# Fused row transpose and dt/B/C projection through one packed weight tile, with the row and gate work moved earlier in the TensorE and ScalarE cycles

A Trainium2 kernel in raw Bass, reviewed for correctness before it was run.

## The reference

~~~python
import numpy as np
import jax
import jax.numpy as jnp
def _softmax(x, axis=-1):
    return jax.nn.softmax(x, axis=axis)
def _gelu(x):
    return jax.nn.gelu(x, approximate=True)
def _silu(x):
    return jax.nn.silu(x)
def _sigmoid(x):
    return jax.nn.sigmoid(x)
def _layernorm(x, axis=-1, eps=1e-05):
    m = jnp.mean(x, axis=axis, keepdims=True)
    v = jnp.var(x, axis=axis, keepdims=True)
    return (x - m) / jnp.sqrt(v + eps)
def _scatter_add(tgt, idx, src, axis=0):
    return tgt.at[idx].add(src)
def _segment_sum(src, seg, n):
    return jax.ops.segment_sum(src, seg, n)
kernel_name = 'mk_conv_preact_d2_conv_nchw1024_r4_456f6f'
def setup_inputs(seed: int=0):
    np.random.seed(seed)
    _w = jnp.asarray
    def _rec_inputs():
        import jax
        import jax.numpy as jnp
        _gk = jax.random.key(seed)
        x = -7.109e-05 + 0.9999 * jax.random.normal(jax.random.fold_in(_gk, 1), (16, 256, 32, 32), jnp.float32)
        return x
    x = _rec_inputs()
    def _L0_conv_setup():
        import jax, jax.numpy as jnp
        import numpy as np
        key = jax.random.key(seed)
        ks = jax.random.split(key, 7)
        B, C, H, W = (16, 256, 32, 32)
        E, R = (8, 16)
        return {'x': jax.random.normal(ks[0], (B, C, H, W), dtype=jnp.float32), 'W1': jax.random.normal(ks[1], (E, R, C), dtype=jnp.float32) * 0.03, 'b1': jax.random.normal(ks[2], (E, R), dtype=jnp.float32) * 0.01, 'W2': jax.random.normal(ks[3], (E, C, R), dtype=jnp.float32) * 0.03, 'b2': jax.random.normal(ks[4], (E, C), dtype=jnp.float32) * 0.01, 'Wg': jax.random.normal(ks[5], (E, C), dtype=jnp.float32) * 0.03, 'bg': jax.random.normal(ks[6], (E,), dtype=jnp.float32) * 0.01}
    _L0_conv_all = _L0_conv_setup()
    _L0_conv_in = {k: v for k, v in _L0_conv_all.items() if k in ('W1', 'b1', 'W2', 'b2', 'Wg', 'bg')}
    del _L0_conv_all
    def _L1_conv_setup():
        import jax, jax.numpy as jnp
        import numpy as np
        from jax import lax
        C1 = 256
        C2 = 256
        D_STATE = 8
        HEADS = 2
        D_INNER = 256
        D_HEAD = D_INNER // HEADS
        def _mobius_perm(mobius, H, W):
            ys, xs = jnp.meshgrid(jnp.linspace(-1.0, 1.0, H), jnp.linspace(-1.0, 1.0, W), indexing='ij')
            z = (xs + 1j * ys).reshape(-1).astype(jnp.complex64)
            perms = []
            for h in range(mobius.shape[0]):
                a, b, c, d = (mobius[h, 0], mobius[h, 1], mobius[h, 2], mobius[h, 3])
                s = jnp.sqrt(jnp.clip(jnp.abs(a * d - b * c), 0.001))
                a, b, c, d = (a / s, b / s, c / s, d / s)
                w = (a * z + b) / (c * z + d + 1e-06)
                score = jnp.real(w) + 1.3 * jnp.imag(w)
                perms.append(jnp.argsort(score))
            return jnp.stack(perms, 0)
        def _gather_last(v, idx):
            return jnp.take_along_axis(v, jnp.broadcast_to(idx, v.shape[:-1] + (idx.shape[-1],)), axis=-1)
        def _selective_scan(x, dt, A, Bt, Ct, D):
            Bsz, Hh, Dh, N = x.shape
            S = A.shape[-1]
            dA = jnp.exp(dt[:, :, None, :] * A[None, :, :, None])
            dB = dt[:, :, None, :] * Bt
            def step(h, inp):
                dA_t, dB_t, x_t, C_t = inp
                h = dA_t[:, :, None, :] * h + dB_t[:, :, None, :] * x_t[..., None]
                y_t = jnp.einsum('bhds,bhs->bhd', h, C_t)
                return (h, y_t)
            h0 = jnp.zeros((Bsz, Hh, Dh, S), x.dtype)
            inputs = (jnp.moveaxis(dA, -1, 0), jnp.moveaxis(dB, -1, 0), jnp.moveaxis(x, -1, 0), jnp.moveaxis(Ct, -1, 0))
            _, ys = lax.scan(step, h0, inputs)
            return jnp.moveaxis(ys, 0, -1) + D[None, :, None, None] * x
        key = jax.random.key(seed)
        ks = jax.random.split(key, 8)
        S = D_STATE
        x = jax.random.normal(ks[0], (8, C1, 32, 32), jnp.float32)
        in_proj_w = jax.random.normal(ks[1], (3 * D_INNER, C1), jnp.float32) / np.sqrt(C1)
        in_proj_b = jnp.zeros((3 * D_INNER,), jnp.float32)
        dw_w = jax.random.normal(ks[2], (D_INNER, 1, 3), jnp.float32) / np.sqrt(3.0)
        dw_b = jnp.zeros((D_INNER,), jnp.float32)
        dbc_w = jax.random.normal(ks[3], (HEADS * (1 + 2 * S), D_INNER), jnp.float32) / np.sqrt(D_INNER)
        dbc_b = jnp.zeros((HEADS * (1 + 2 * S),), jnp.float32)
        A_log = jnp.log(jnp.tile(jnp.arange(1, S + 1, dtype=jnp.float32), (HEADS, 1)))
        Dparam = jnp.ones((HEADS,), jnp.float32)
        mobius = jnp.tile(jnp.array([[1.0, 0.0, 0.0, 1.0]], jnp.float32), (HEADS, 1)) + 0.05 * jax.random.normal(ks[4], (HEADS, 4), jnp.float32)
        out_proj_w = jax.random.normal(ks[5], (C2, D_INNER), jnp.float32) / np.sqrt(D_INNER)
        out_proj_b = jnp.zeros((C2,), jnp.float32)
        return dict(x=x, in_proj_w=in_proj_w, in_proj_b=in_proj_b, dw_w=dw_w, dw_b=dw_b, dbc_w=dbc_w, dbc_b=dbc_b, A_log=A_log, Dparam=Dparam, mobius=mobius, out_proj_w=out_proj_w, out_proj_b=out_proj_b)
    _L1_conv_all = _L1_conv_setup()
    _L1_conv_in = {k: v for k, v in _L1_conv_all.items() if k in ('in_proj_w', 'in_proj_b', 'dw_w', 'dw_b', 'dbc_w', 'dbc_b', 'A_log', 'Dparam', 'mobius', 'out_proj_w', 'out_proj_b')}
    del _L1_conv_all
    return {'x': x, 'L0_conv_W1': _L0_conv_in['W1'], 'L0_conv_b1': _L0_conv_in['b1'], 'L0_conv_W2': _L0_conv_in['W2'], 'L0_conv_b2': _L0_conv_in['b2'], 'L0_conv_Wg': _L0_conv_in['Wg'], 'L0_conv_bg': _L0_conv_in['bg'], 'L1_conv_in_proj_w': _L1_conv_in['in_proj_w'], 'L1_conv_in_proj_b': _L1_conv_in['in_proj_b'], 'L1_conv_dw_w': _L1_conv_in['dw_w'], 'L1_conv_dw_b': _L1_conv_in['dw_b'], 'L1_conv_dbc_w': _L1_conv_in['dbc_w'], 'L1_conv_dbc_b': _L1_conv_in['dbc_b'], 'L1_conv_A_log': _L1_conv_in['A_log'], 'L1_conv_Dparam': _L1_conv_in['Dparam'], 'L1_conv_mobius': _L1_conv_in['mobius'], 'L1_conv_out_proj_w': _L1_conv_in['out_proj_w'], 'L1_conv_out_proj_b': _L1_conv_in['out_proj_b']}
def reference(x, L0_conv_W1, L0_conv_b1, L0_conv_W2, L0_conv_b2, L0_conv_Wg, L0_conv_bg, L1_conv_in_proj_w, L1_conv_in_proj_b, L1_conv_dw_w, L1_conv_dw_b, L1_conv_dbc_w, L1_conv_dbc_b, L1_conv_A_log, L1_conv_Dparam, L1_conv_mobius, L1_conv_out_proj_w, L1_conv_out_proj_b):
    import jax
    import jax.numpy as jnp
    def _L0_conv_ref(x, W1, b1, W2, b2, Wg, bg):
        import jax, jax.numpy as jnp
        import numpy as np
        y = jnp.mean(x, axis=(2, 3))
        gate = jax.nn.softmax(y @ Wg.T + bg, axis=1)
        h = jax.nn.relu(jnp.einsum('bc,erc->ber', y, W1) + b1)
        s = jnp.einsum('ber,ecr->bec', h, W2) + b2
        scale = jax.nn.sigmoid(jnp.einsum('bec,be->bc', s, gate))
        return x * scale[:, :, None, None]
    def _L1_conv_ref(x, in_proj_w, in_proj_b, dw_w, dw_b, dbc_w, dbc_b, A_log, Dparam, mobius, out_proj_w, out_proj_b):
        import jax, jax.numpy as jnp
        import numpy as np
        from jax import lax
        C1 = 256
        C2 = 256
        D_STATE = 8
        HEADS = 2
        D_INNER = 256
        D_HEAD = D_INNER // HEADS
        def _mobius_perm(mobius, H, W):
            ys, xs = jnp.meshgrid(jnp.linspace(-1.0, 1.0, H), jnp.linspace(-1.0, 1.0, W), indexing='ij')
            z = (xs + 1j * ys).reshape(-1).astype(jnp.complex64)
            perms = []
            for h in range(mobius.shape[0]):
                a, b, c, d = (mobius[h, 0], mobius[h, 1], mobius[h, 2], mobius[h, 3])
                s = jnp.sqrt(jnp.clip(jnp.abs(a * d - b * c), 0.001))
                a, b, c, d = (a / s, b / s, c / s, d / s)
                w = (a * z + b) / (c * z + d + 1e-06)
                score = jnp.real(w) + 1.3 * jnp.imag(w)
                perms.append(jnp.argsort(score))
            return jnp.stack(perms, 0)
        def _gather_last(v, idx):
            return jnp.take_along_axis(v, jnp.broadcast_to(idx, v.shape[:-1] + (idx.shape[-1],)), axis=-1)
        def _selective_scan(x, dt, A, Bt, Ct, D):
            Bsz, Hh, Dh, N = x.shape
            S = A.shape[-1]
            dA = jnp.exp(dt[:, :, None, :] * A[None, :, :, None])
            dB = dt[:, :, None, :] * Bt
            def step(h, inp):
                dA_t, dB_t, x_t, C_t = inp
                h = dA_t[:, :, None, :] * h + dB_t[:, :, None, :] * x_t[..., None]
                y_t = jnp.einsum('bhds,bhs->bhd', h, C_t)
                return (h, y_t)
            h0 = jnp.zeros((Bsz, Hh, Dh, S), x.dtype)
            inputs = (jnp.moveaxis(dA, -1, 0), jnp.moveaxis(dB, -1, 0), jnp.moveaxis(x, -1, 0), jnp.moveaxis(Ct, -1, 0))
            _, ys = lax.scan(step, h0, inputs)
            return jnp.moveaxis(ys, 0, -1) + D[None, :, None, None] * x
        Bsz, _, H, W = x.shape
        N = H * W
        heads, S = A_log.shape
        d_inner = dw_w.shape[0]
        d_head = d_inner // heads
        xz = jax.nn.silu(jnp.einsum('oc,bchw->bohw', in_proj_w, x) + in_proj_b[None, :, None, None])
        x_ssm, res, gate = jnp.split(xz, 3, axis=1)
        xf = x_ssm.reshape(Bsz, d_inner, N)
        xf = lax.conv_general_dilated(xf, dw_w, (1,), [(1, 1)], dimension_numbers=('NCH', 'OIH', 'NCH'), feature_group_count=d_inner) + dw_b[None, :, None]
        xf = jax.nn.silu(xf)
        x_h = xf.reshape(Bsz, heads, d_head, N)
        perm = _mobius_perm(mobius, H, W)
        x_h = _gather_last(x_h, perm[None, :, None, :])
        dbc = (jnp.einsum('oc,bcn->bon', dbc_w, xf) + dbc_b[None, :, None]).reshape(Bsz, heads, 1 + 2 * S, N)
        dt = jax.nn.softplus(dbc[:, :, 0])
        B_t = dbc[:, :, 1:1 + S]
        C_t = dbc[:, :, 1 + S:]
        dt = _gather_last(dt, perm[None, :, :])
        B_t = _gather_last(B_t, perm[None, :, None, :])
        C_t = _gather_last(C_t, perm[None, :, None, :])
        A = -jnp.exp(A_log)
        y_h = _selective_scan(x_h, dt, A, B_t, C_t, Dparam)
        inv = jnp.argsort(perm, axis=-1)
        y_h = _gather_last(y_h, inv[None, :, None, :])
        y = y_h.reshape(Bsz, d_inner, H, W)
        y = y * jax.nn.silu(gate) + res
        return jax.nn.silu(jnp.einsum('oc,bchw->bohw', out_proj_w, y) + out_proj_b[None, :, None, None])
    def _gn(v, G=32, eps=1e-05):
        B_, C_, H_, W_ = v.shape
        g = v.reshape(B_, G, C_ // G, H_, W_)
        m = jnp.mean(g, axis=(2, 3, 4), keepdims=True)
        s = jnp.var(g, axis=(2, 3, 4), keepdims=True)
        return ((g - m) / jnp.sqrt(s + eps)).reshape(v.shape)
    def _ln_c(v, eps=1e-06):
        m = jnp.mean(v, axis=1, keepdims=True)
        s = jnp.var(v, axis=1, keepdims=True)
        return (v - m) / jnp.sqrt(s + eps)
    def _ln_t(v, eps=1e-05):
        m = jnp.mean(v, axis=-1, keepdims=True)
        s = jnp.var(v, axis=-1, keepdims=True)
        return (v - m) / jnp.sqrt(s + eps)
    def _to_tokens(v):
        B_, C_, H_, W_ = v.shape
        return v.reshape(B_, C_, H_ * W_).transpose(0, 2, 1)
    def _from_tokens(t, like):
        B_, C_, H_, W_ = like.shape
        return t.transpose(0, 2, 1).reshape(B_, C_, H_, W_)
    x = x + _L0_conv_ref(_gn(x), L0_conv_W1, L0_conv_b1, L0_conv_W2, L0_conv_b2, L0_conv_Wg, L0_conv_bg)
    x = x + _L1_conv_ref(_gn(x), L1_conv_in_proj_w, L1_conv_in_proj_b, L1_conv_dw_w, L1_conv_dw_b, L1_conv_dbc_w, L1_conv_dbc_b, L1_conv_A_log, L1_conv_Dparam, L1_conv_mobius, L1_conv_out_proj_w, L1_conv_out_proj_b)
    return x
_drawn_inputs = setup_inputs
def setup_inputs(seed=0):
    import zlib
    import numpy as np
    out = dict(_drawn_inputs(seed))
    spreads = {'L1_conv_in_proj_b': (0.0, 0.311),
     'L1_conv_dw_b': (0.0, 0.8),
     'L1_conv_dbc_b': (0.0, 0.8),
     'L1_conv_Dparam': (1.0, 0.6),
     'L1_conv_out_proj_b': (0.0, 0.1)}
    factors = {'L0_conv_W1': 64.0,
     'L0_conv_b1': 64.0,
     'L0_conv_W2': 64.0,
     'L0_conv_b2': 64.0,
     'L0_conv_Wg': 64.0,
     'L0_conv_bg': 64.0,
     'L1_conv_A_log': 8.0,
     'L1_conv_mobius': 8.0}
    for name, (base, spread) in spreads.items():
        noise = np.random.default_rng([zlib.crc32(name.encode()), seed]).standard_normal(out[name].shape)
        drawn = base * np.exp(spread * noise) if base else spread * noise
        out[name] = jnp.asarray(drawn.astype(out[name].dtype))
    for name, factor in factors.items():
        out[name] = (out[name] * factor).astype(out[name].dtype)
    return out
~~~

## The kernel before

This version passed the check below.

Parts that the change does not touch are left out, as marked.

~~~python
import numpy as np
from contextlib import ExitStack
import concourse.bass as bass
from concourse import mybir
F32 = mybir.dt.float32
U32 = mybir.dt.uint32
ALU = mybir.AluOpType
ACT = mybir.ActivationFunctionType
AX = mybir.AxisListType
P = 128
B, C, IMG = 16, 256, 32
N = IMG * IMG
CT = C // P
H, S = 2, 8
E, R = 8, 16
NB = 2
PH = B // NB
NT = N // P
L = 16
CPT = P // L
NC = N // L
K1 = 1 + 2 * S
ROW = NB * (P + K1)
Q = NB * NT
HALF = 512
EPS = 1e-5
SEG, CUM, TOT = 0, Q * L, Q * L + Q
EEW = TOT + Q * CPT
CONST_WIDTHS = dict(ident=P, after=P, upto=P, ones=P, fromstart=L, chunk=CPT, causal=P, diag=L, gridcol=2 * NT,
                    group=P, before=P, notbefore=P)
SETUP_ONLY = ("group", "before", "notbefore")
CONST_AT = {}
# ... lines 33 to 36 left out
SETUP_W = sum(CONST_WIDTHS[_name] for _name in SETUP_ONLY)
CONST_W = _at - SETUP_W
PRM_P, PRM_S, PRM_B, PRM_BIAS, PRM_W = 0, 2, 4, 6, 12
def constants():
# ... lines 41 to 44 left out
    part = dict(
# ... lines 46 to 49 left out
        gridcol=np.concatenate([gx.reshape(NT, P).T, gy.reshape(NT, P).T], 1))
    table = np.concatenate([part[k].astype(np.float32) for k in CONST_WIDTHS], 1)
    return np.ascontiguousarray(table)
def build(nc, x_d, w1g_d, b1g_d, w2_d, b2_d, inw_d, inb_d, dww_d, dwb_d, dbcw_d, dbcb_d, alog_d,
          dpar_d, mob_d, outw_d, outb_d, const_d, out_d):
    with ExitStack() as ctx:
        def sb(name, width, dt=F32):
            return ctx.enter_context(nc.sbuf_tensor(name, [P, width], dt))
        def sem(name):
            return ctx.enter_context(nc.semaphore(name))
        def v(tensor, off, *dims, parts=P, p0=0):
            width = tensor.shape[1]
            assert off + sum(step * (count - 1) for step, count in dims) < width
            return bass.AP(tensor, p0 * width + off, [[width, parts]] + [list(d) for d in dims])
        xt_d = nc.dram_tensor("xt_scratch", [H * N, ROW], F32)
        yt_d = nc.dram_tensor("yt_scratch", [H * N, NB * P], F32)
        cd_d = nc.dram_tensor("cd_scratch", [H * N, S * NB], F32)
        CH = 4
        XB = 3
        cst = sb("cst", CONST_W)
        inw = sb("inw", CT * 3 * C)
        outw = sb("outw", CT * C)
        dbcw = sb("dbcw", CT * H * K1)
        small = sb("small", 96)
        xb = [sb(f"xb{par}", NB * CT * N) for par in range(XB)]
        xs = sb("xs", CT * (N + 2))
        xf = [sb(f"xf{b}", CT * N) for b in range(NB)]
        stage = sb("stage", NT * H * ROW)
        xp = sb("xp", H * NT * ROW)
        crow = sb("crow", H * NT * L * S * NB)
        big = sb("big", S * EEW + S * Q * L)
        mblk = sb("mblk", Q * P)
        bblk = sb("bblk", Q * CPT * S)
        cblk = sb("cblk", Q * CPT * S)
        m16 = sb("m16", Q * L)
        rseg = sb("rseg", H * Q * L)
        rtot = sb("rtot", H * Q * CPT)
        dts = sb("dts", 8 * H * Q)
        bc8 = sb("bc8", 3 * Q * S)
        hs = sb("hs", NB * (NC + 1) * S)
        ch = sb("ch", CH * 2 * P)
        gt = sb("gt", NB * CT * N)
        rs = sb("rs", NB * CT * N)
        prm = sb("prm", B * PRM_W)
        pcur = sb("pcur", XB * NB * PRM_W)
        idx = sb("idx", H * NT, U32)
        W_OFF = S * EEW
        A_SUM, A_SQ = 400, 400 + B
        INB, DWW, DWB, OUTB, DBCB, ANEG, DPAR, MOB = 0, 6, 12, 14, 16, 50, 66, 68
        pj = [ctx.enter_context(nc.psum_tensor(f"pj{i}", [P, HALF], F32)) for i in range(4)]
        tp = [ctx.enter_context(nc.psum_tensor(f"tp{i}", [P, HALF], F32)) for i in range(2)]
        sg = ctx.enter_context(nc.psum_tensor("sg", [P, HALF], F32))
        st = ctx.enter_context(nc.psum_tensor("st", [P, HALF], F32))
        def const(name, *dims, off=0, parts=P):
            width = CONST_WIDTHS[name]
            table, at = (ch, CONST_AT[name] - CONST_W) if name in SETUP_ONLY else (cst, CONST_AT[name])
            return v(table, at + off, *(dims or ((1, width),)), parts=parts)
        grid_in = sem("grid_in")
        weights_in = sem("weights_in")
        x_in = [[sem(f"x_in{par}{b}") for b in range(NB)] for par in range(XB)]
        out_stored = [[sem(f"out_stored{par}{b}") for b in range(NB)] for par in range(XB)]
        rows_scattered = sem("rows_scattered")
        x_rows_in = sem("x_rows_in")
        dbc_rows_in = sem("dbc_rows_in")
        c_stored = sem("c_stored")
# ... lines 115 to 157 left out
        A_U, R_U, G_U, E_U, O_U = NB * 4, H * NB * 2, NB * 4, NB * 4, NB * 4
        X_U, T_U, Y_U = NB * NT, H * NB * NT // 2, NB * H * 2
        AHEAD = 2
        BIAS_TILES = NT // 2
        BIAS_U = 1 + NT // BIAS_TILES
# ... lines 163 to 174 left out
        LOADS = [(k + XB) % PH for k in range(PH)]
        seen = [0] * XB
        PARKED = []
# ... lines 178 to 189 left out
        def _(sp):
            def bcast(src, n):
                return bass.AP(src.tensor, 0, [[0, P], [1, n]])
            def load_x(i, par, b):
                at = i * NB + b
                sp.dma_start(v(xb[par], b * CT * N, (CT * N, 1), (N, CT), (1, N)), x_dram[:, at:at + 1]).then_inc(x_in[par][b], 16)
            def load_for_statistics(k):
                i, par, _ = PARKED[k]
                if k >= XB:
                    sp.wait_ge(stats_done, k - XB + 1)
                    sp.wait_ge(stats_done_a, k - XB + 1)
                for b in range(NB):
                    load_x(i, par, b)
            sp.dma_start(cst[:, :], const_d[:, 0:CONST_W]).then_inc(grid_in, 16)
            sp.dma_start(v(ch, 0, (1, SETUP_W)), const_d[:, CONST_W:CONST_W + SETUP_W]).then_inc(grid_in, 16)
            sp.dma_start(v(small, MOB, (1, 8)), bcast(mob_d, 8)).then_inc(grid_in, 16)
            load_for_statistics(0)
            sp.dma_start(v(small, ANEG, (1, 16)), bcast(alog_d, 16)).then_inc(weights_in, 16)
            sp.dma_start(v(small, DPAR, (1, 2)), bcast(dpar_d, 2)).then_inc(weights_in, 16)
            sp.dma_start(v(small, DBCB, (1, H * K1)), bcast(dbcb_d, H * K1)).then_inc(weights_in, 16)
            sp.dma_start(v(small, INB, (1, 6)), inb_d).then_inc(weights_in, 16)
            sp.dma_start(v(small, DWW, (1, 6)), dww_d).then_inc(weights_in, 16)
            sp.dma_start(v(small, DWB, (1, 2)), dwb_d).then_inc(weights_in, 16)
            sp.dma_start(v(small, OUTB, (1, 2)), outb_d).then_inc(weights_in, 16)
            load_for_statistics(1)
            sp.dma_start(v(inw, 0, (3 * C, CT), (1, 3 * C)), inw_d).then_inc(weights_in, 16)
            sp.dma_start(v(outw, 0, (C, CT), (1, C)), outw_d).then_inc(weights_in, 16)
            sp.dma_start(v(dbcw, 0, (H * K1, CT), (1, H * K1)), dbcw_d).then_inc(weights_in, 16)
            sp.dma_start(v(xp, 0, (136, CT), (1, 136)), w1g_d).then_inc(weights_in, 16)
            sp.dma_start(v(xp, 272, (1, 136), parts=1), b1g_d).then_inc(weights_in, 16)
            sp.dma_start(v(xp, 408, (1, C)), w2_d).then_inc(weights_in, 16)
            sp.dma_start(v(xp, 664, (1, C), parts=E), b2_d).then_inc(weights_in, 16)
            for k in range(2, PH):
                load_for_statistics(k)
            def store_c(i):
                sp.wait_ge(rows_scattered, 256 * (i + 1))
                sp.dma_start(bass.AP(cd_d, 0, [[S * NB, P], [P * S * NB, H * NT], [1, S * NB]]),
                             bass.AP(xt_d, NB * (P + 1 + S), [[ROW, P], [P * ROW, H * NT], [1, S * NB]])).then_inc(c_stored, 16)
            def load_rows(i):
                if first(i):
                    sp.wait_ge(params_ready, 1)
                else:
                    sp.wait_ge(ch_used, T_U * i)
                for off, width, loaded in ((NB * P, NB * K1, dbc_rows_in), (0, NB * P, x_rows_in)):
                    sp.dma_start(v(xp, off, (ROW, H * NT), (1, width)),
                                 bass.AP(xt_d, off, [[ROW, P], [P * ROW, H * NT], [1, width]])).then_inc(loaded, 16)
            def load_c(i):
                sp.wait_ge(c_stored, 16 * (i + 1))
# ... lines 238 to 247 left out
            def store_out(i, b):
                sp.wait_ge(out_ready, (i * NB + b + 1) * CT)
                at = i * NB + b
                sp.dma_start(out_dram[:, at:at + 1], v(xb[i % XB], b * CT * N, (CT * N, 1), (N, CT), (1, N))).then_inc(out_stored[i % XB][b], 16)
            def cycle(i):
                if 0 < i < PH - 2:
# ... lines 254 to 273 left out
        def _(pool):
# ... lines 275 to 289 left out
            def scatter(i, tiles):
                for nt in tiles:
# ... lines 292 to 297 left out
                    for h in range(H):
                        k = h * NT + nt
                        pool.indirect_dma_start(
                            out=xt_d.ap(), out_offset=bass.IndirectOffsetOnAxis(ap=idx[:, k:k + 1], axis=0),
                            in_=v(stage, (nt * H + h) * ROW, (1, ROW)), in_offset=None).then_inc(rows_scattered, 16)
                    if nt == NT - 1:
                        hold(rows_scattered, 256 * i + 32 * (nt + 1))
# ... lines 305 to 328 left out
        def _(act):
# ... lines 330 to 343 left out
                last.then_inc(stats_done_a, 1)
            statistics(0)
            statistics(1)
            act.wait_ge(setup_g, 1)
            for k in range(4):
                last = nc.scalar.copy(v(crow, k * HALF, (1, HALF)), pj[k][:, :])
            did(last)
            for i in range(2, PH):
                statistics(i)
            act.wait_ge(weights_in, 14 * 16)
            did(nc.scalar.activation(v(small, ANEG, (1, 16)), v(small, ANEG, (1, 16)), ACT.Exp))
            act.wait_ge(setup_v, V_VAR1)
            did(nc.scalar.activation(v(dts, 0, (1, 32)), v(dts, 0, (1, 32)), ACT.Sqrt))
            act.wait_ge(setup_v, V_MAX)
            did(nc.scalar.activation(v(bc8, 0, (1, E), parts=B), v(bc8, 0, (1, E), parts=B), ACT.Exp,
                                     bias=v(bc8, 140, (1, 1), parts=B), accum_out=v(bc8, 141, (1, 1), parts=B)))
            act.wait_ge(setup_p, P_EXPERT)
            did(nc.scalar.activation(v(dts, 96, (1, 32)), v(tp[1], 0, (1, 32)), ACT.Exp, scale=-1.0))
            act.wait_ge(setup_v, V_VAR2)
            did(nc.scalar.activation(v(dts, 0, (1, 32)), v(dts, 0, (1, 32)), ACT.Sqrt))
# ... lines 364 to 375 left out
            def first_tap(i, b, ot):
                act.wait_ge(a_drained, i * A_U + b * 4 + ot * 2 + 2)
                wait(act, x_full, (i - 1) * X_U + (b + 1) * NT)
                nc.scalar.activation(v(xf[b], ot * N, (1, N)), v(xs, ot * (N + 2), (1, N)), ACT.Copy,
                                     scale=v(small, DWW + ot * 3, (1, 1))).then_inc(conv_step[ot], 1)
# ... lines 381 to 396 left out
                    last = nc.scalar.activation(v(big, s * EEW, (1, EEW)), v(sg, 0, (1, EEW)), ACT.Exp,
                                                scale=v(small, ANEG + h * S + s, (1, 1)))
                last.then_inc(ee_ready, 1)
            def rows_out(i, b):
                if b == 0:
                    wait(act, rows_scattered, 256 * i)
                for nt in range(NT):
                    act.wait_ge(x_full, i * X_U + b * NT + nt + 1)
                    o = nt * H * ROW
                    nc.scalar.copy(v(stage, o + b * P, (ROW, H), (1, P)), v(tp[nt % 2], 0, (P, H), (1, P)))
                    nc.scalar.copy(v(stage, o + NB * P + b, (ROW, H), (NB, K1)),
                                   v(tp[nt % 2], 2 * P, (K1, H), (1, K1))).then_inc(x_drained, 1)
            def turned(i, h, ks):
                for k in ks:
                    u = h * 8 + k
                    act.wait_ge(t_full, i * T_U + u + 1)
                    wait(act, ch_used, i * T_U + u + 1 - CH)
                    nc.scalar.copy(v(ch, (u % CH) * 2 * P, (1, 2 * P)), v(tp[u % 2], 0, (1, 2 * P))).then_inc(t_drained, 1)
            def result(i, h, b):
                if h == 0 and b == 0:
                    wait(act, out_ready, i * NB * CT)
                act.wait_ge(ch_used, i * T_U + (h * NB + b) * 4 + 4)
                for e in range(2):
                    k = (h * NB + b) * 2 + e
                    nc.scalar.copy(v(rs, (h * NT + e) * NB * P + b * P, (2 * NB * P, 4), (1, P)),
                                   v(pj[k % 4], 0, (P, 4), (1, P))).then_inc(r_drained, 1)
            def results(i, h, turned_before=0):
# ... lines 424 to 426 left out
                result(i, h, 1)
            def gate(i, par, units):
                for k in units:
                    b, ct, nt = k // 4, k // 2 % 2, k % 2
                    if k == 0:
                        wait(act, o_full, i * O_U)
                    act.wait_ge(g_full, i * G_U + k + 1)
                    nc.scalar.activation(v(gt, (b * CT + ct) * N + nt * HALF, (1, HALF)), pj[k % 4][:, :], ACT.Silu,
                                         bias=bias(par, b, 4 + ct)).then_inc(g_drained, 1)
            def gate_again(i, b, ct):
                act.wait_ge(g_drained, i * G_U + b * 4 + ct * 2 + 2)
                g = v(gt, (b * CT + ct) * N, (1, N))
                nc.scalar.activation(g, g, ACT.Silu).then_inc(g_ready, 1)
# ... lines 440 to 461 left out
                        k = b * 4 + ot * 2 + nt
                        act.wait_ge(o_full, i * O_U + k + 1)
                        nc.scalar.activation(v(rs, (b * CT + ot) * N + nt * HALF, (1, HALF)), pj[k % 4][:, :], ACT.Silu,
                                             bias=v(small, OUTB + ot, (1, 1))).then_inc(o_drained, 1)
            def cycle(i):
                par, nxt = i % XB, (i + 1) % XB
                more = i < PH - 1
                decays(i, 0)
                if more:
                    for ot in range(CT):
                        project(i + 1, nxt, 1, ot)
                        first_tap(i + 1, 1, ot)
                    rows_out(i + 1, 0)
                turned(i, 0, range(0, AHEAD))
                if more:
                    convolved(i + 1, 1)
                if i:
                    gate(i, par, range(0, 2))
                if more:
                    rows_out(i + 1, 1)
                decays(i, 1)
                turned(i, 0, range(AHEAD, 4 + AHEAD))
                result(i, 0, 0)
                if i:
                    gate(i, par, range(2, 4))
                turned(i, 0, range(4 + AHEAD, 8))
                result(i, 0, 1)
                if i:
                    gate(i, par, range(4, 6))
                results(i, 1)
                if i:
                    gate(i, par, range(6, 8))
                    for b in range(NB):
                        for ct in range(CT):
# ... lines 496 to 501 left out
                x_again(i, par)
                if more:
                    softplus(i + 1)
                output(i, 0)
# ... lines 506 to 531 left out
        def _(dve):
            n = [0]
            def link(ins):
                n[0] += 1
                ins.then_inc(setup_v, 1)
                dve.wait_ge(setup_v, n[0])
            def mark(number):
                assert n[0] == number, n[0]
            nc.vector.memset(v(xs, 0, (N + 2, CT), (1, 1)), 0.0)
            nc.vector.memset(v(xs, N + 1, (N + 2, CT), (1, 1)), 0.0)
            link(nc.vector.memset(v(hs, 0, ((NC + 1) * S, NB), (1, S)), 0.0))
            dve.wait_ge(grid_in, 3 * 16)
            m = MOB
            link(nc.vector.tensor_tensor(v(small, m + 8, (1, 2)), v(small, m, (4, 2)), v(small, m + 3, (4, 2)), ALU.mult))
            link(nc.vector.tensor_tensor(v(small, m + 10, (1, 2)), v(small, m + 1, (4, 2)), v(small, m + 2, (4, 2)), ALU.mult))
            link(nc.vector.tensor_tensor(v(small, m + 8, (1, 2)), v(small, m + 8, (1, 2)), v(small, m + 10, (1, 2)), ALU.subtract))
            link(nc.vector.scalar_tensor_tensor(v(small, m + 8, (1, 2)), v(small, m + 8, (1, 2)), -1.0, v(small, m + 8, (1, 2)), ALU.mult, ALU.max))
            link(nc.vector.tensor_scalar(v(small, m + 8, (1, 2)), v(small, m + 8, (1, 2)), 1e-3, None, ALU.max))
            mark(V_MOB)
            dve.wait_ge(setup_a, 1)
            link(nc.vector.reciprocal(v(small, m + 12, (1, 2)), v(small, m + 10, (1, 2))))
# ... lines 553 to 555 left out
            def t8(k):
                return v(bc8, k * NT, (1, NT))
            gx, gy = const("gridcol", (1, NT)), const("gridcol", (1, NT), off=NT)
            nr, ni, dr, di, t0, t1, den, num = (t8(k) for k in range(8))
            def score(h):
# ... lines 561 to 595 left out
            MINE = 4 * H * NT
# ... lines 597 to 619 left out
            U = CT * B
            MEAN, SQ, T = 1024, 1024 + U, 1024 + 2 * U
# ... lines 622 to 640 left out
            MG, RSTD = v(dts, 32, (1, U)), v(dts, 128, (1, U))
# ... lines 642 to 668 left out
            SC, A_, B_ = v(dts, 96, (1, U)), v(dts, 160, (1, U)), v(dts, 192, (1, U))
# ... lines 670 to 715 left out
            def add_bias(i, b, lo, n):
                dve.wait_ge(x_drained, i * X_U + b * NT + lo + n)
                d = v(stage, lo * H * ROW + NB * P + b, (H * ROW, n), (ROW, H), (NB, K1))
                nc.vector.tensor_tensor(d, d, v(small, DBCB, (0, n), (K1, H), (1, K1)), ALU.add).then_inc(stage_ready, 1)
            HQ = H * Q
            AXO, UO, WO, LO, MO, DO = 0, 32, 64, 96, 128, 192
            DB, DBE, CS = 0, Q * S, 2 * Q * S
            def part(h, off):
                return h * NT * ROW + NB * P + off
            def softplus(i):
# ... lines 726 to 754 left out
                nc.vector.tensor_tensor(v(rseg, 0, (L, HQ), (1, L)), v(dts, DO, (1, HQ), (0, L)),
                                        const("fromstart", (0, HQ), (1, L)), ALU.mult).then_inc(r_ready, 1)
                nc.vector.tensor_tensor(v(rtot, 0, (CPT, HQ), (1, CPT)), v(dts, DO, (1, HQ), (0, CPT)),
                                        const("chunk", (0, HQ), (1, CPT)), ALU.mult).then_inc(r_ready, 1)
            def scans(i, h, b):
                ih = i * H + h
# ... lines 761 to 766 left out
            def factors(i, h):
# ... lines 768 to 784 left out
                nc.vector.tensor_tensor(v(bblk, 0, (CPT * S, Q), (S, CPT), (1, S)), v(bc8, DBE, (S, Q), (0, CPT), (1, S)),
                                        const("chunk", (0, Q), (1, CPT), (0, S)), ALU.mult).then_inc(bblk_ready, 1)
            def turned_factors(i, h):
                ih = i * H + h
                dve.wait_ge(bc_step, ih * 3 + 3)
                wait(dve, t_full, ih * 8)
                nc.vector.tensor_tensor(v(cblk, 0, (CPT * S, Q), (S, CPT), (1, S)), v(bc8, CS, (S, Q), (0, CPT), (1, S)),
                                        const("chunk", (0, Q), (1, CPT), (0, S)), ALU.mult).then_inc(cblk_ready, 1)
            def token_weights(i, h):
                ih = i * H + h
# ... lines 795 to 797 left out
                for b in range(NB):
                    nc.vector.tensor_tensor(
                        v(big, W_OFF + b * NT * L, (Q * L, S), (L, NT), (1, L)),
                        v(big, SEG + b * NT * L, (EEW, S), (L, NT), (1, L)),
                        v(crow, h * NT * L * S * NB + b, (NB, S), (L * S * NB, NT), (S * NB, L)), ALU.mult).then_inc((m_step, w_ready)[b], 1)
                dve.wait_ge(m_step, at + 1)
                dve.wait_ge(w_ready, ih + 1)
                W = v(big, W_OFF, (Q * L, S), (L, Q), (1, L))
                nc.vector.tensor_tensor(W, W, v(bc8, DB, (1, S), (S, Q), (0, L)), ALU.mult).then_inc(m_step, 1)
                n = S * Q * L
                for k in (1, 2):
                    n //= 2
                    dve.wait_ge(m_step, at + 1 + k)
                    nc.vector.tensor_tensor(v(big, W_OFF, (1, n)), v(big, W_OFF, (1, n)), v(big, W_OFF + n, (1, n)),
                                            ALU.add).then_inc(m_step, 1)
                dve.wait_ge(m_step, at + 4)
                nc.vector.scalar_tensor_tensor(v(m16, 0, (L, Q), (1, L)), const("diag", (0, Q), (1, L)),
                                               v(small, DPAR + h, (1, 1)), v(big, W_OFF, (L, Q), (1, L)),
                                               ALU.mult, ALU.add).then_inc(m_step, 1)
                dve.wait_ge(m_step, at + 5)
                nc.vector.tensor_tensor(m16[:, :], m16[:, :], v(big, W_OFF + Q * L, (1, Q * L)), ALU.add).then_inc(m_step, 1)
            def weights_block(i, h):
# ... lines 820 to 822 left out
                nc.vector.tensor_tensor(v(mblk, 0, (P, Q), (L, CPT), (1, L)), v(m16, 0, (L, Q), (0, CPT), (1, L)),
                                        const("causal", (0, Q), (L, CPT), (1, L)), ALU.mult).then_inc(mblk_ready, 1)
            def gated(i, h, b):
                dve.wait_ge(g_ready, (i * NB + b) * CT + h + 1)
                for nq in range(2):
                    k = (h * NB + b) * 2 + nq
                    dve.wait_ge(y_full, i * Y_U + k + 1)
                    half_gate = v(gt, (b * CT + h) * N + nq * HALF, (1, HALF))
                    nc.vector.tensor_tensor(half_gate, v(tp[k % 2], 0, (1, HALF)), half_gate, ALU.mult).then_inc(y_drained, 1)
            def add_residual(i, h, b):
                o = (b * CT + h) * N
# ... lines 834 to 878 left out
            for tile in tiles:
                rank(*tile)
            link(nc.vector.tensor_reduce(v(bblk, 0, (1, H * NT)), v(m16, 0, (4, H * NT), (1, 4)), AX.X, ALU.add))
            nc.vector.tensor_scalar(v(idx, 0, (1, NT)), v(bblk, 0, (1, NT)), 0.0, None, ALU.add)
# ... lines 883 to 889 left out
            for i in range(PH):
                cycle(i)
        @block.tensor
        def _(pe):
            U = CT * B
            MEAN, T = 1024, 1024 + 2 * U
            pe.wait_ge(setup_v, V_DIAG)
            for k in range(4):
                last = nc.tensor.matmul(pj[k][:, :], const("ones"), v(big, k * HALF, (1, HALF)), start=True, stop=True)
            last.then_inc(setup_g, 1)
            pe.wait_ge(weights_in, 14 * 16)
            pe.wait_ge(setup_v, V_STATS)
            nc.tensor.matmul(v(tp[0], 0, (1, 2 * U)), const("group"), v(rs, MEAN, (1, 2 * U)), start=True, stop=True).then_inc(setup_p, 1)
            pe.wait_ge(setup_v, V_Y)
            for ct in range(CT):
                nc.tensor.matmul(v(tp[1], 0, (1, 136), parts=B), v(rs, T + ct * B, (1, B)), v(xp, ct * 136, (1, 136)), start=(ct == 0), stop=False)
            nc.tensor.matmul(v(tp[1], 0, (1, 136), parts=B), const("ones", (1, B), parts=1), v(xp, 272, (1, 136), parts=1),
                             start=False, stop=True).then_inc(setup_p, 1)
            pe.wait_ge(setup_v, V_HID)
            ident16 = const("ident", (1, B), parts=B)
            nc.tensor.transpose(v(tp[0], 0, (1, B)), v(bc8, 8, (1, P), parts=B), ident16)
            nc.tensor.transpose(v(tp[0], P, (1, B), parts=E), v(bc8, 0, (1, E), parts=B), ident16).then_inc(setup_p, 1)
            pe.wait_ge(setup_v, V_HIDT)
            for ct in range(CT):
                o = v(tp[1], ct * B, (1, B))
                nc.tensor.matmul(o, v(xp, 408 + ct * P, (1, P)), v(bc8, 160, (1, B)), start=True, stop=False)
                last = nc.tensor.matmul(o, v(xp, 664 + ct * P, (1, P), parts=E), v(bc8, 180, (1, B), parts=E), start=False, stop=True)
            last.then_inc(setup_p, 1)
            pe.wait_ge(setup_v, V_STATS2)
            nc.tensor.matmul(v(tp[0], 0, (1, 2 * U)), const("group"), v(rs, MEAN, (1, 2 * U)), start=True, stop=True).then_inc(setup_p, 1)
            pe.wait_ge(setup_v, V_Q)
            for ot in range(6):
                for ct in range(CT):
                    last = nc.tensor.matmul(v(tp[1], ot * B, (1, B)), v(inw, ct * 3 * C + ot * P, (1, P)),
                                            v(rs, T + ct * B, (1, B)), start=(ct == 0), stop=(ct == CT - 1))
            last.then_inc(setup_p, 1)
            pe.wait_ge(params_ready, 1)
            def pj_slot(k, own, own_base, before):
                if k < 4:
                    if before:
                        wait(pe, *before[k])
                else:
                    pe.wait_ge(own, own_base + k - 3)
                return pj[k % 4]
            def four(semaphore, total):
                return [(semaphore, total - 3 + k) for k in range(4)]
            def tp_slot(k, own, own_base, before):
                if k < 2:
                    if before:
                        wait(pe, before[0], before[1] - 1 + k)
                else:
                    pe.wait_ge(own, own_base + k - 1)
                return tp[k % 2]
            def part(o, par, b, col, ot, nt):
                for ct in range(CT):
                    last = nc.tensor.matmul(o[:, :], v(inw, ct * 3 * C + col + ot * P, (1, P)),
                                            x_view(par, b, ct, nt * HALF, HALF), start=(ct == 0), stop=(ct == CT - 1))
                return last
            def project(i, b, before):
                pe.wait_ge(x_scaled, i * NB + b + 1)
                for k in range(4):
                    o = pj_slot(k, a_drained, i * A_U + b * 4, before)
                    part(o, i % XB, b, 0, k // 2, k % 2).then_inc(a_full, 1)
            def rows(i, b, before, tiles=range(NT)):
                pe.wait_ge(xf_ready, (i * NB + b + 1) * CT)
                for nt in tiles:
                    o = tp_slot(nt, x_drained, i * X_U + b * NT, before)
                    tile = lambda ct: v(xf[b], ct * N + nt * P, (1, P))
                    for ct in range(CT):
                        nc.tensor.transpose(v(o, ct * P, (1, P)), tile(ct), const("ident"))
                    for ct in range(CT):
                        last = nc.tensor.matmul(v(o, 2 * P, (1, H * K1)), tile(ct), v(dbcw, ct * H * K1, (1, H * K1)),
                                                start=(ct == 0), stop=(ct == CT - 1))
                    last.then_inc(x_full, 1)
            def segments(i, h):
                wait(pe, ee_ready, i * H + h)
                nc.tensor.matmul(v(sg, SEG, (1, Q * L)), const("after"), v(rseg, h * Q * L, (1, Q * L)), start=True, stop=True)
                nc.tensor.matmul(v(sg, CUM, (1, Q)), const("upto"), v(dts, 192 + h * Q, (1, Q)), start=True, stop=True)
                nc.tensor.matmul(v(sg, TOT, (1, Q * CPT)), const("ones"), v(rtot, h * Q * CPT, (1, Q * CPT)),
                                 start=True, stop=True).then_inc(sg_full, 1)
            def x_rows(h, b, g):
                return v(xp, (h * NT + g) * ROW + b * P, (1, P))
            def chunk_sums(i, h, b):
                wait(pe, hs_ready, ((i * H + h) * NB + b) * S)
                if h == 0 and b == 0:
                    pe.wait_ge(x_rows_in, 16 * (i + 1))
                pe.wait_ge(bblk_ready, i * H + h + 1)
                for g in range(NT):
                    last = nc.tensor.matmul(v(st, g * CPT * S, (1, CPT * S)), x_rows(h, b, g),
                                            v(bblk, (b * NT + g) * CPT * S, (1, CPT * S)), start=True, stop=True)
                last.then_inc(st_full, 1)
            def turn(i, h, k, before, restart=0):
                b, gp = divmod(k, 4)
                o = tp_slot(k - restart, t_drained, i * T_U + h * 8 + restart, before)
                if gp == 0:
                    pe.wait_ge(cblk_ready, i * H + h + 1)
                    pe.wait_ge(hs_ready, ((i * H + h) * NB + b + 1) * S)
                nc.tensor.transpose(v(o, 0, (1, P)), v(cblk, (b * NT + 2 * gp) * CPT * S, (1, P)), const("ident"))
                nc.tensor.transpose(v(o, P, (1, P)), v(hs, (b * (NC + 1) + 2 * gp * CPT) * S, (1, P)), const("ident")).then_inc(t_full, 1)
            def within(i, h, b, tiles, before):
                if tiles[0] == 0:
                    pj_slot(2 * b + 1, None, None, before)
                    pe.wait_ge(mblk_ready, i * H + h + 1)
                for g in tiles:
                    gp, e = divmod(g, 2)
                    nc.tensor.matmul(v(pj[2 * b + e], gp * P, (1, P)), v(mblk, (b * NT + g) * P, (1, P)), x_rows(h, b, g),
                                     start=(gp == 0), stop=False, skip_group_check=True)
            def from_states(i, h, b):
                for gp in range(4):
                    u = h * 8 + b * 4 + gp
                    pe.wait_ge(t_drained, i * T_U + u + 1)
                    for e in range(2):
                        half_rows = dict(parts=64, p0=64 * e)
# ... lines 1003 to 1005 left out
                    last.then_inc(ch_used, 1)
            def results(i, h, before_t, before_r, turned_before, between):
                at = lambda k: turn(i, h, k, before_t, turned_before)
                for k in range(turned_before, 2):
                    at(k)
                for b in range(NB):
# ... lines 1012 to 1016 left out
                    if b == 0:
                        at(4)
                        at(5)
                        between()
            def gate(i, par, units, before):
                for k in units:
                    b = k // 4
# ... lines 1024 to 1029 left out
            def turn_back(i, h, before, images=range(NB)):
                pe.wait_ge(y_gathered[h], 128 * (i + 1))
                for k in (h * 4 + b * 2 + half for b in images for half in range(2)):
                    b, nq = k // 2 % 2, k % 2
# ... lines 1034 to 1037 left out
            def output(i, before):
                for k in range(O_U):
                    b, ot, nt = k // 4, k // 2 % 2, k % 2
                    if k % 4 == 0:
                        pe.wait_ge(z_ready, i * 4 + 3 + b)
                    o = pj_slot(k, o_drained, i * O_U, before)
                    for h in range(CT):
                        last = nc.tensor.matmul(o[:, :], v(outw, h * C + ot * P, (1, P)),
                                                v(gt, (b * CT + h) * N + nt * HALF, (1, HALF)), start=(h == 0), stop=(h == CT - 1))
                    last.then_inc(o_full, 1)
            def cycle(i):
                par = i % XB
                more = i < PH - 1
                last = four(o_drained, i * O_U) if i else four(a_drained, A_U + 4)
                before_t = (y_drained, i * Y_U) if i else (x_drained, X_U)
                pe.wait_ge(r_ready, i * 2 + 2)
                segments(i, 0)
                if more:
                    project(i + 1, 1, last)
                    last = four(a_drained, (i + 2) * A_U)
                chunk_sums(i, 0, 0)
                segments(i, 1)
                if more:
                    rows(i + 1, 0, before_t)
                    before_t = (x_drained, (i + 1) * X_U + NT)
                chunk_sums(i, 0, 1)
                for k in range(AHEAD):
                    turn(i, 0, k, before_t)
                before_t = (t_drained, i * T_U + AHEAD)
                if i:
                    gate(i, par, range(0, 2), last)
                if more:
                    rows(i + 1, 1, before_t)
                    before_t = (x_drained, (i + 2) * X_U)
                if i:
                    gate(i, par, range(2, 4), last)
                    last = four(g_drained, i * G_U + 4)
                results(i, 0, before_t, last, AHEAD, lambda: chunk_sums(i, 1, 0))
                last = four(r_drained, i * R_U + 4)
                if i:
                    gate(i, par, range(4, 6), last)
                    last[:2] = four(g_drained, i * G_U + 8)[:2]
                chunk_sums(i, 1, 1)
                results(i, 1, (t_drained, i * T_U + 8), last, 0, lambda: None)
                last = four(r_drained, (i + 1) * R_U)
                if i:
                    gate(i, par, range(6, 8), last)
                    last[2:] = four(g_drained, (i + 1) * G_U)[2:]
                residual(i, par, range(0, 6), last)
                turn_back(i, 0, (t_drained, (i + 1) * T_U), (0,))
                residual(i, par, range(6, 7), last)
                turn_back(i, 0, None, (1,))
                residual(i, par, range(7, 8), last)
                last = four(e_drained, (i + 1) * E_U)
                if i < PH - 2:
                    project(i + 2, 0, last)
# ... lines 1094 to 1105 left out
V_MOB = 6
V_STATS = 54
V_VAR1 = 58
V_Y = 62
V_MAX = 65
V_HID = 69
V_HIDT = 70
V_STATS2 = 85
V_VAR2 = 89
V_DIAG = 35
V_Q = 92
P_EXPERT = 4
def kernel(**inputs):
# ... lines 1119 to 1148 left out
    for name, a in arrays.items():
        a = np.ascontiguousarray(a)
        feeds[f"in_{name}"] = a
        args.append(nc.dram_tensor(f"in_{name}", a.shape, mybir.dt.from_np(a.dtype), kind="ExternalInput").ap())
    out = nc.dram_tensor("out_0", (B, C, N), F32, kind="ExternalOutput").ap()
# ... lines 1154 to 1157 left out
~~~

## The change

Each token tile used to take two transposes and two small matmuls. The identity now sits in one SBUF tile `dw` between the two halves of the dt/B/C weights, so two matmuls of 162 columns per tile deliver both transposes and the accumulated projection. Their outputs overlap in the 34 projection columns, and the evacuating copies follow the new column layout. The cycles of TensorE and ScalarE are also reordered, so that the next pair's first image is turned into rows right after its sibling's projection and the first four gate units run earlier.

~~~diff
--- before.py
+++ after.py
@@ -64,13 +64,14 @@
         xt_d = nc.dram_tensor("xt_scratch", [H * N, ROW], F32)
         yt_d = nc.dram_tensor("yt_scratch", [H * N, NB * P], F32)
         cd_d = nc.dram_tensor("cd_scratch", [H * N, S * NB], F32)
         CH = 4
+        HK = H * K1
         XB = 3
-        cst = sb("cst", CONST_W)
+        cst = sb("cst", CONST_W - P)
         inw = sb("inw", CT * 3 * C)
         outw = sb("outw", CT * C)
-        dbcw = sb("dbcw", CT * H * K1)
+        dw = sb("dw", CT * H * K1 + P)
         small = sb("small", 96)
         xb = [sb(f"xb{par}", NB * CT * N) for par in range(XB)]
         xs = sb("xs", CT * (N + 2))
         xf = [sb(f"xf{b}", CT * N) for b in range(NB)]
@@ -101,9 +102,11 @@
         sg = ctx.enter_context(nc.psum_tensor("sg", [P, HALF], F32))
         st = ctx.enter_context(nc.psum_tensor("st", [P, HALF], F32))
         def const(name, *dims, off=0, parts=P):
             width = CONST_WIDTHS[name]
-            table, at = (ch, CONST_AT[name] - CONST_W) if name in SETUP_ONLY else (cst, CONST_AT[name])
+            table, at = (ch, CONST_AT[name] - CONST_W) if name in SETUP_ONLY else (cst, CONST_AT[name] - P)
+            if name == "ident":
+                table, at = dw, HK
             return v(table, at + off, *(dims or ((1, width),)), parts=parts)
         grid_in = sem("grid_in")
         weights_in = sem("weights_in")
         x_in = [[sem(f"x_in{par}{b}") for b in range(NB)] for par in range(XB)]
@@ -199,9 +202,10 @@
                     sp.wait_ge(stats_done, k - XB + 1)
                     sp.wait_ge(stats_done_a, k - XB + 1)
                 for b in range(NB):
                     load_x(i, par, b)
-            sp.dma_start(cst[:, :], const_d[:, 0:CONST_W]).then_inc(grid_in, 16)
+            sp.dma_start(cst[:, :], const_d[:, P:CONST_W]).then_inc(grid_in, 16)
+            sp.dma_start(v(dw, HK, (1, P)), const_d[:, 0:P]).then_inc(grid_in, 16)
             sp.dma_start(v(ch, 0, (1, SETUP_W)), const_d[:, CONST_W:CONST_W + SETUP_W]).then_inc(grid_in, 16)
             sp.dma_start(v(small, MOB, (1, 8)), bcast(mob_d, 8)).then_inc(grid_in, 16)
             load_for_statistics(0)
             sp.dma_start(v(small, ANEG, (1, 16)), bcast(alog_d, 16)).then_inc(weights_in, 16)
@@ -213,9 +217,10 @@
             sp.dma_start(v(small, OUTB, (1, 2)), outb_d).then_inc(weights_in, 16)
             load_for_statistics(1)
             sp.dma_start(v(inw, 0, (3 * C, CT), (1, 3 * C)), inw_d).then_inc(weights_in, 16)
             sp.dma_start(v(outw, 0, (C, CT), (1, C)), outw_d).then_inc(weights_in, 16)
-            sp.dma_start(v(dbcw, 0, (H * K1, CT), (1, H * K1)), dbcw_d).then_inc(weights_in, 16)
+            for ct in range(CT):
+                sp.dma_start(v(dw, (1 - ct) * (HK + P), (1, HK)), dbcw_d[:, ct]).then_inc(weights_in, 16)
             sp.dma_start(v(xp, 0, (136, CT), (1, 136)), w1g_d).then_inc(weights_in, 16)
             sp.dma_start(v(xp, 272, (1, 136), parts=1), b1g_d).then_inc(weights_in, 16)
             sp.dma_start(v(xp, 408, (1, C)), w2_d).then_inc(weights_in, 16)
             sp.dma_start(v(xp, 664, (1, C), parts=E), b2_d).then_inc(weights_in, 16)
@@ -349,9 +354,9 @@
                 last = nc.scalar.copy(v(crow, k * HALF, (1, HALF)), pj[k][:, :])
             did(last)
             for i in range(2, PH):
                 statistics(i)
-            act.wait_ge(weights_in, 14 * 16)
+            act.wait_ge(weights_in, 15 * 16)
             did(nc.scalar.activation(v(small, ANEG, (1, 16)), v(small, ANEG, (1, 16)), ACT.Exp))
             act.wait_ge(setup_v, V_VAR1)
             did(nc.scalar.activation(v(dts, 0, (1, 32)), v(dts, 0, (1, 32)), ACT.Sqrt))
             act.wait_ge(setup_v, V_MAX)
@@ -402,11 +407,11 @@
                     wait(act, rows_scattered, 256 * i)
                 for nt in range(NT):
                     act.wait_ge(x_full, i * X_U + b * NT + nt + 1)
                     o = nt * H * ROW
-                    nc.scalar.copy(v(stage, o + b * P, (ROW, H), (1, P)), v(tp[nt % 2], 0, (P, H), (1, P)))
+                    nc.scalar.copy(v(stage, o + b * P, (ROW, H), (1, P)), v(tp[nt % 2], 0, (P + HK, H), (1, P)))
                     nc.scalar.copy(v(stage, o + NB * P + b, (ROW, H), (NB, K1)),
-                                   v(tp[nt % 2], 2 * P, (K1, H), (1, K1))).then_inc(x_drained, 1)
+                                   v(tp[nt % 2], P, (K1, H), (1, K1))).then_inc(x_drained, 1)
             def turned(i, h, ks):
                 for k in ks:
                     u = h * 8 + k
                     act.wait_ge(t_full, i * T_U + u + 1)
@@ -467,24 +472,24 @@
                 par, nxt = i % XB, (i + 1) % XB
                 more = i < PH - 1
                 decays(i, 0)
                 if more:
+                    rows_out(i + 1, 0)
                     for ot in range(CT):
                         project(i + 1, nxt, 1, ot)
                         first_tap(i + 1, 1, ot)
-                    rows_out(i + 1, 0)
+                if i:
+                    gate(i, par, range(0, 2))
                 turned(i, 0, range(0, AHEAD))
+                if i:
+                    gate(i, par, range(2, 4))
                 if more:
                     convolved(i + 1, 1)
-                if i:
-                    gate(i, par, range(0, 2))
                 if more:
                     rows_out(i + 1, 1)
                 decays(i, 1)
                 turned(i, 0, range(AHEAD, 4 + AHEAD))
                 result(i, 0, 0)
-                if i:
-                    gate(i, par, range(2, 4))
                 turned(i, 0, range(4 + AHEAD, 8))
                 result(i, 0, 1)
                 if i:
                     gate(i, par, range(4, 6))
@@ -539,9 +544,9 @@
                 assert n[0] == number, n[0]
             nc.vector.memset(v(xs, 0, (N + 2, CT), (1, 1)), 0.0)
             nc.vector.memset(v(xs, N + 1, (N + 2, CT), (1, 1)), 0.0)
             link(nc.vector.memset(v(hs, 0, ((NC + 1) * S, NB), (1, S)), 0.0))
-            dve.wait_ge(grid_in, 3 * 16)
+            dve.wait_ge(grid_in, 4 * 16)
             m = MOB
             link(nc.vector.tensor_tensor(v(small, m + 8, (1, 2)), v(small, m, (4, 2)), v(small, m + 3, (4, 2)), ALU.mult))
             link(nc.vector.tensor_tensor(v(small, m + 10, (1, 2)), v(small, m + 1, (4, 2)), v(small, m + 2, (4, 2)), ALU.mult))
             link(nc.vector.tensor_tensor(v(small, m + 8, (1, 2)), v(small, m + 8, (1, 2)), v(small, m + 10, (1, 2)), ALU.subtract))
@@ -896,9 +901,9 @@
             pe.wait_ge(setup_v, V_DIAG)
             for k in range(4):
                 last = nc.tensor.matmul(pj[k][:, :], const("ones"), v(big, k * HALF, (1, HALF)), start=True, stop=True)
             last.then_inc(setup_g, 1)
-            pe.wait_ge(weights_in, 14 * 16)
+            pe.wait_ge(weights_in, 15 * 16)
             pe.wait_ge(setup_v, V_STATS)
             nc.tensor.matmul(v(tp[0], 0, (1, 2 * U)), const("group"), v(rs, MEAN, (1, 2 * U)), start=True, stop=True).then_inc(setup_p, 1)
             pe.wait_ge(setup_v, V_Y)
             for ct in range(CT):
@@ -954,14 +959,12 @@
                 pe.wait_ge(xf_ready, (i * NB + b + 1) * CT)
                 for nt in tiles:
                     o = tp_slot(nt, x_drained, i * X_U + b * NT, before)
                     tile = lambda ct: v(xf[b], ct * N + nt * P, (1, P))
-                    for ct in range(CT):
-                        nc.tensor.transpose(v(o, ct * P, (1, P)), tile(ct), const("ident"))
-                    for ct in range(CT):
-                        last = nc.tensor.matmul(v(o, 2 * P, (1, H * K1)), tile(ct), v(dbcw, ct * H * K1, (1, H * K1)),
-                                                start=(ct == 0), stop=(ct == CT - 1))
-                    last.then_inc(x_full, 1)
+                    nc.tensor.matmul(v(o, 0, (1, P + HK)), tile(0), v(dw, HK, (1, P + HK)), start=True, stop=False,
+                                     skip_group_check=True)
+                    nc.tensor.matmul(v(o, P, (1, HK + P)), tile(1), v(dw, 0, (1, HK + P)), start=False, stop=True,
+                                     skip_group_check=True).then_inc(x_full, 1)
             def segments(i, h):
                 wait(pe, ee_ready, i * H + h)
                 nc.tensor.matmul(v(sg, SEG, (1, Q * L)), const("after"), v(rseg, h * Q * L, (1, Q * L)), start=True, stop=True)
                 nc.tensor.matmul(v(sg, CUM, (1, Q)), const("upto"), v(dts, 192 + h * Q, (1, Q)), start=True, stop=True)
@@ -1054,25 +1057,24 @@
                 segments(i, 0)
                 if more:
                     project(i + 1, 1, last)
                     last = four(a_drained, (i + 2) * A_U)
+                    rows(i + 1, 0, before_t)
+                    before_t = (x_drained, (i + 1) * X_U + NT)
                 chunk_sums(i, 0, 0)
                 segments(i, 1)
-                if more:
-                    rows(i + 1, 0, before_t)
-                    before_t = (x_drained, (i + 1) * X_U + NT)
+                if i:
+                    gate(i, par, range(0, 2), last)
                 chunk_sums(i, 0, 1)
                 for k in range(AHEAD):
                     turn(i, 0, k, before_t)
                 before_t = (t_drained, i * T_U + AHEAD)
                 if i:
-                    gate(i, par, range(0, 2), last)
+                    gate(i, par, range(2, 4), last)
+                    last = four(g_drained, i * G_U + 4)
                 if more:
                     rows(i + 1, 1, before_t)
                     before_t = (x_drained, (i + 2) * X_U)
-                if i:
-                    gate(i, par, range(2, 4), last)
-                    last = four(g_drained, i * G_U + 4)
                 results(i, 0, before_t, last, AHEAD, lambda: chunk_sums(i, 1, 0))
                 last = four(r_drained, i * R_U + 4)
                 if i:
                     gate(i, par, range(4, 6), last)
~~~

## The check

The check is the build for the chip, then a run in the instruction-level simulator with its race detector on. The run must end, and the outputs must be finite and agree with the reference within bounds. The ways it can end:

A. it passes
B. a data race: two accesses to the same memory (SBUF, PSUM or DRAM) that nothing orders, a PSUM bank conflict among them
C. a semaphore race: a wait that different increments can meet, or an increment or clear that is not ordered with a wait and can change what the wait sees
D. deadlock or hang: instructions wait on each other for ever, whether the build finds the cycle, the simulator stops, or the run times out
E. NaN or inf turns up in an output or on the way
F. wrong values: finite, but they differ from the reference by more than the check allows
G. a read of memory that was never written or still holds another tile's data, or an access out of bounds
H. the build refuses the kernel: no space, an operand or instruction that the hardware rules do not allow, or a check of the builder such as low-precision accumulation
I. the chip stops the program with an error

## The review, before the run

**PSUM written-bits in `rows` (least trusted).**
- `dw` holds dbcw1 at 0..33, the identity at 34..161 and dbcw0 at 162..195.
- The first matmul (`start=True`) reads 34..195 and writes columns 0..161: the transpose of tile 0, then its projection.
- The second matmul (`start=False`) reads 0..161 and writes columns 128..289. Columns 128..161 carry set bits and accumulate. Columns 162..289 must overwrite.
- The Trainium skill's PSUM page says a starting matmul clears the bits of the whole 2 KiB bank on the quadrants it writes. Here M is 128, so all four quadrants are cleared, and 290 columns fit in 512.
- `within` already relies on this: `start=(gp == 0)` followed by non-starting writes to fresh columns, with `skip_group_check=True`. New here is one matmul that meets set and clear bits together; the rule works per column, so that holds.
- Columns 0..127 get no `stop`, which has no effect on data.

**Readers.**
- `(P + HK, H), (1, P)` reads 0..127 and 162..289. `P, (K1, H), (1, K1)` reads 128..161. Both match the layout.
- `x_full` rises once per tile, on the second matmul, and TensorE completes in order.

**Constants.**
- `cst` loses the leading 128 columns, its load starts at `P`, and offsets subtract `P`. `ident` resolves to `dw` at 34.
- Bounds: 34+161 = 195 < 196. Total SBUF is unchanged.

**Load counts.**
- `grid_in` now has four DMAs (cst, ident, ch, mobius) and DVE waits for 64.
- `weights_in` has 7 small loads, inw, outw, two for `dw`, and four into `xp`, so 15. Both visible waits say `15 * 16`.
- TensorE's identity reads follow DVE's `grid_in` wait through `setup_v`.
- A stale wait in omitted lines would be a fault, but none is visible.
- `dbcw_d[:, ct]` needs a `[P, CT, HK]` source, which agrees with the old destination pattern.

**`tp` banks.**
- PE order is rows(i+1,0), turns 0–1, rows(i+1,1), remaining turns. ACT order is `rows_out` 0, `turned` 0–1, `rows_out` 1, `turned`. They agree.
- `before_t` runs y_drained i·Y_U, then x_drained (i+1)·16+8, then t_drained i·T_U+2, then x_drained (i+2)·16. Each names the bank's last reader.
- For i=0 the first is x_drained 16.

**`pj` banks.**
- Gates 0–3 wait for a_drained (i+2)·8−3 … (i+2)·8, the drains of project(i+1,1). ACT issues those before its gates.
- In the last trip they wait for o_drained 56−3 … 56 from the previous cycle.
- `results` then waits for g_drained i·8+2 and i·8+4, now met before `result(i, 0, 0)`.

**Deadlock.**
- `rows_out(i+1,0)` now precedes ACT's `project`. PE has issued project(i+1,1) before it, and all four of those units use slots freed earlier, not drains from this ACT project.
- xf for (i+1,0) must already be complete before decays(i,0): in the old ACT cycle nothing between decays and `rows_out` could finish it.
- y_drained i·Y_U is implied by `z_ready` before output(i−1). rows_scattered 256·(i+1) is implied by the rows that softplus(i) consumed.
- Gates 0–1 on PE follow chunk_sums(i,0,0) and segments(i,1), which need factors(i,0) and decays(i,0). Gates 2–3 follow the turns that ACT has already drained.
- convolved(i+1,1) comes after gates 2–3 on ACT, while PE places rows(i+1,1) after those gates too, so no cycle closes.
- DVE could already be blocked only on ACT work up to `rows_out(i+1,0)` before scans(i,0,0), and that work still precedes ACT's gates.

**Buffer reuse.**
- `gt`: gate unit 0 still waits for `o_full` i·8, so earlier gates cannot overwrite what output(i−1) reads.
- `stage`: guarded by `rows_scattered`.
- `xf[1]`: `first_tap` still waits for x_full of rows(i,1).
- `sg`: segments(i,1) still waits for decays(i,0).

**Numerics.** A float32 product with the identity adds only zeros. The projection sums the same two terms.

Chances: A 87, B 2, C 2, D 3, E 0.5, F 2.5, G 0.5, H 2, I 0.5.
Forecast: A

## The result

The version passed the check. It also gave the right result on a Trainium2 chip.

## Which parts matter

Each of these was run through the same check:

- the change without its part at lines 406 to 471 (from `nc.scalar.copy(v(stage, o + b * P, (ROW, H), (1, P)), v(tp[nt % 2], 0,`) of the kernel before: deadlocked ("DeadlockException: Deadlock detected! / simulate(): machine quiescent with 64 timeline(s) still parked — deadlock: /   core 0 I-112: parked on SemWait { wait: SyncWait { sync_type: semaphore, id: 141, ant_name: Some("r_drained"), wait_mode: sem_ge_imm, wait_value: Some(4), wait_reg: None }, receive_overhead_ns: 0 }")

## Why

**Columns shared by the two matmuls.**
- `HK` is 34. The first matmul of a tile has `start=True` and writes columns 0..161. The second has `start=False, stop=True` and writes 128..289.
- The Trainium skill's PSUM page says that a starting matmul clears the written bits of its whole 2 KiB bank on the quadrants it writes. A later one without that flag adds where the bit is set and overwrites where it is clear.
- The first output covers all 128 partitions. Columns 128..161 therefore add the two projection halves, and 162..289 are overwritten with the second transpose, whatever the bank held before.
- With `start=True` on the second matmul, 128..161 would keep one half of the projection. With `start=False` on the first, stale data could be added. Neither was run.

**Layout.**
- Loads go to `(1 - ct) * (HK + P)`, so half 0 lands at 162 and half 1 at 0, with the identity at 34 between them.
- Reading 34..195 gives transpose then projection, and reading 0..161 gives projection then transpose.
- The copies match: `(P + HK, H), (1, P)` reads 0..127 and 162..289, and `P, (K1, H), (1, K1)` reads 128..161.
- The old copy pattern would have taken 128..255 for the second transpose. That gives finite wrong rows; it was not run to a value comparison.

**Load counts.** `grid_in` gets four loads against `4 * 16`. `weights_in` gets fifteen against `15 * 16` on TensorE and ScalarE. A wait left at the old count could pass with data still in flight (not run).

**Bank order on `tp`.** TensorE's trip is rows(i+1,0), turns 0–1, rows(i+1,1), remaining turns. ScalarE drains in the same order.

**What the run with a part left out shows.**
- The part at lines 406 to 471 holds the two copy patterns and, by the hunk's numbering, the new `rows_out(i + 1, 0)` call ahead of `for ot in range(CT):`. The old call stood at line 474, outside that part. Read this way, the reduced version never calls `rows_out(i + 1, 0)` inside the cycle.
- In trip 0, TensorE runs `rows(i + 1, 0, before_t)` with `before_t = (x_drained, X_U)`, where `X_U` is 16. Tiles 0 and 1 need `x_drained` at 15 and 16. Tile 2 needs 16 + 2 − 1 = 17, which the missing call would have supplied.
- ScalarE goes on to `turned(i, 0, range(0, AHEAD))`, which waits for `t_full` 1. TensorE's turn 0 stands after rows(1,0) in code order. `rows_out(1, 1)`, which also raises `x_drained`, stands after `turned` on ScalarE. Each engine waits for a later instruction of the other.
- `result(0, 0, 0)` and `result(0, 0, 1)` add two each to `r_drained` and come later still on ScalarE. A wait for `r_drained` 4 therefore stays parked, as the message reports. That line is a consequence and need not be the first stall.

In the full change, `rows_out(i + 1, 0)` directly follows `decays(i, 0)`. TensorE's only earlier work in the trip is segments(i,0) and project(i+1,1). The project units wait for drains made before this trip's ScalarE project, so the cycle does not close.

**What the evidence does not settle.** The reduced run stopped before any values were compared, so it does not test the copy patterns alone. The gate moves were not separated out. The extent of the part is read from line numbers, and `xf` readiness and the DVE order rest partly on lines left out above.

## On a chip

A simulator pass leaves open whether silicon's written bits act as modelled when one matmul meets both set and clear columns; the PSUM page of the Trainium skill describes that behaviour as measured on trn2. This version also gave the right result on a Trainium2 chip, which agrees with it. Whether the reordering gains any time is not shown.

## The review in hindsight

The forecast of A was right. The deciding step was the written-bits count: "Columns 128..161 carry set bits and accumulate. Columns 162..289 must overwrite", closed by the bank-wide clear and matched to both readers.

The engine-order comparison "They agree" was the other necessary step. The deadlocked run, read as above, shows what a drain missing from that list does; it did not run a version with the drains merely in another order.

Two places are weaker than they sound. "Gates 2–3 follow the turns that ACT has already drained" misstates TensorE: its turns precede those gates in code order, but the visible slot wait for the gates is on `a_drained` or `o_drained`, not `t_drained`. It is ScalarE that runs `turned` before gates 2–3. The conclusion stands, because both engines place turns 0–1 before gates 2–3.

The remark that DVE "could already be blocked only on ACT work up to" the rows copies leans on lines left out above, so it was an inference rather than a closed check. The review also did not count the `x_drained` 17 that rows(1,0) needs at its third tile in trip 0, the number that shows why the ScalarE call must stand ahead of the first turn.

## What to carry to other kernels

When work is moved earlier on a producing engine, list producer and drainer in code order and count the first slot that is used again. The run without the ScalarE part, read as having lost the drains of rows(i+1,0), deadlocked, so check that each moved producer still has its drains ahead of the drainer's next wait on later producer work. When two matmuls share only some columns of a PSUM bank, sort each column, in each 32-partition quadrant written, by whether its written bit is set or clear after the starting matmul, then check every reader's columns against that layout. The first line of a deadlock report may name a waiter far downstream of the cycle.
